# A change to a kernel

A Trainium2 kernel in raw Bass. Each change is traced through the code before it is run; then its result is given, and at the end why.

## The inputs

The reference program's inputs, by name, type and shape:

~~~text
x: float32 [3125, 64]
src: int32 [100000]
dst: int32 [100000]
edge_weight: float32 [100000]
L1_gnn_W_self: float32 [64, 64]
L1_gnn_b_self: float32 [64]
L1_gnn_W_neigh: float32 [64, 64]
L1_gnn_b_neigh: float32 [64]
L2_gnn_Wxz: float32 [3, 64, 64]
L2_gnn_bxz: float32 [64]
L2_gnn_Whz: float32 [3, 64, 64]
L2_gnn_bhz: float32 [64]
L2_gnn_Wxr: float32 [3, 64, 64]
L2_gnn_bxr: float32 [64]
L2_gnn_Whr: float32 [3, 64, 64]
L2_gnn_bhr: float32 [64]
L2_gnn_Wxh: float32 [3, 64, 64]
L2_gnn_bxh: float32 [64]
L2_gnn_Whh: float32 [3, 64, 64]
L2_gnn_bhh: float32 [64]
L3_gnn_qTrans: float32 [64, 64]
L3_gnn_kTrans: float32 [64, 64]
L3_gnn_vTrans: float32 [64, 64]
~~~

## The kernel

This version passes the check below. Parts that the changes do not touch are left out, as marked.

~~~python
import math
from contextlib import ExitStack
import concourse.bass as bass
from concourse import mybir
P = 128
N = 3125
D = 64
E = 100000
HEADS = 4
HD = D // HEADS
T = -(-N // P)
NR = T * P
LAST = N - (T - 1) * P
G = 10
GE = G * P
NG = -(-E // GE)
ECP = NG * G
# ... lines 18 to 20 left out
CHUNK_TILES = -(-ECP // P)
TAIL = 2
OWN_AT = [sum(G - i for i in range(j)) * P for j in range(G + 1)]
# ... lines 24 to 28 left out
assert NG % 2 and LOADS_FROM + LOAD_EVERY * (T - 1) <= NG
PAD = NR - 1
BANK = 512
CHUNKS = [(c, min(BANK, NR - c)) for c in range(0, NR, BANK)]
# ... lines 33 to 40 left out
SLOTS = 12
ROUNDS = (NG - 1) // SLOTS
# ... lines 43 to 57 left out
def rows_of(k):
    half = T * BANK // 2
    return [k["held"][0:NPART * HD, w * half:(w + 1) * half].bitcast(BF16).rearrange("p (h n) -> p h n", h=HEADS)
            for w in range(2)]
def place_rows(eng, k, parts_dram, side, n, placed):
    cols = slice(CHUNKS[n][0], sum(CHUNKS[n]))
    for i, part in enumerate((QPART, KPART)[side]):
        eng.dma_start(rows_of(k)[side][i * HD:(i + 1) * HD, :, cols],
                      parts_dram[part, side, :, :, cols].rearrange("h d n -> d h n")).then_inc(placed[n], 16)
def gnn_layers(nc, x, src, dst, edge_weight, W_self, b_self, W_neigh, b_neigh,
               Wxz, bxz, bhz, Wxh, bxh, bhh, qTrans, kTrans, vTrans, out):
    with ExitStack() as ctx:
# ... lines 70 to 76 stand in the diff
            "x": sb("x_nodes", [P, T, D], F32),
            "h": sb("h", [P, T, D], F32),
            "stat": sb("stat", [P, 3, T], F32),
            "acc": sb("acc", [P, T, D], F32),
            "held": sb("held", [P, T * BANK], F32),
            "ident": sb("ident", [P, P], F32),
            "deg_in": sb("deg_in", [P, T], F32),
            "deg_out": sb("deg_out", [P, T], F32),
            "w_self": sb("w_self", [D + 1, D], F32),
            "w_neigh": sb("w_neigh", [P, D], F32),
            "cheb0": sb("cheb0", [D + 1, 2 * D], F32),
            "cheb1": sb("cheb1", [P, 2 * D], F32),
            "cheb2": sb("cheb2", [P, 2 * D], F32),
            "qk": sb("qk", [D, 2 * D], F32),
            "v": sb("v", [D, D], F32),
        }
        parts_dram = nc.dram_tensor("parts_dram", [3, 2, HEADS, HD, NR], BF16, kind="Internal").ap()
# ... lines 94 to 100 stand in the diff
            attention_layer(nc, c, k, sb, counts_dram, parts_dram, rows_stored, q_placed, k_placed, out)
def tiles_of(n):
    c0, w = CHUNKS[n]
    return slice(c0 // P, (c0 + w) // P)
# ... lines 105 to 117 left out
def carver(area):
    used = [0]
    def take(shape, dt):
        view, used[0] = carve(area, used[0], shape, dt)
# ... lines 122 to 128 stand in the diff
        return c.enter_context(nc.semaphore(name))
    x, h, stat, acc = k["x"], k["h"], k["stat"], k["acc"]
    ring_area = sb("ring", [P, PIECES * 4 * PIECE * P], F32, c)
    kept_area = sb("resident", [P, 4 * 4 * PIECE * P], F32, c)
    scaled_area = sb("scaled", [P, 2 * T * D + 2 * BANK], F32, c)
    c_tile = sb("c_tile", [P, 2, T, P], F32, c)
    ZEROS = 2 * NR // 4
    raw = [P, CHUNK_TILES, P]
    take = carver(ring_area)
    src_i, dst_i, high_i = take(raw, I32), take(raw, I32), take(raw, I32)
    w_raw, keys_raw, low_raw, high_raw = [take(raw, F32) for _ in range(4)]
    keys, dst_row, dst_tile, w_e = [take([P, ECP], F32) for _ in range(4)]
    parts = take([P, ECP, 6], BF16)
    parts_g = take([P, 2, G, 6], BF16)
# ... lines 143 to 149 stand in the diff
    w_tile = k["held"][:, 2 * NR:3 * NR].rearrange("p (s c) -> p s c", c=P)
    zeros = acc[:].rearrange("p t f -> p (t f)")
    take = carver(k["held"][:, 3 * NR:4 * NR])
    deg_parts = take([P, T, T], F32)
# ... lines 154 to 159 stand in the diff
    ones_f, not_before, rows_iota = take([P, P], F32), take([P, P], F32), take([P, P], F32)
    tiles_iota, partition = take([P, T], F32), take([P, 1], F32)
    landed_count, group_less = take([P, 1], F32), take([P, 1], F32)
    extremes, group_extremes = take([P, 2, NG], F32), take([NG, 2], F32)
    uses, tile_uses = take([NG, 2, T], F32), take([T, 2], F32)
    schedule, load_at = take([1, 2, T], F32), take([1, T + 1], F32)
    zeroed_need, zero_need = take([1, NG], I32), take([1, T], I32)
    load_need, store_need = take([1, T], I32), take([1, T], I32)
    neigh_in, self_in = take([D, 2, D], F32), take([D, D], F32)
    bias_in, cheb2_in = take([D + 1, 3 * D], F32), take([D, 2 * D], F32)
    take = carver(scaled_area)
    xs, y_t = take([P, 2, T, D], F32), take([P, 2, BANK], F32)
    term = sb("term", [P, 4, 2 * D], F32, c)
    halves_sum = sb("halves_sum", [P, D], F32, c)
# ... lines 174 to 180 stand in the diff
    kept = kept_area[:].rearrange("p (q j s c) -> p q j s c", q=4, s=PIECE, c=P)
    spare = c_tile[:, 1].rearrange("p s c -> p (s c)")[:, 0:math.prod(piece)]
    resident = [[held[:, q] for q in range(PIECES)],
                [kept[:, q] for q in range(4)] + [spare.rearrange("p (j s c) -> p j s c", s=PIECE, c=P)]]
    h_t = c_tile[0:D + 1, 1].rearrange("p s c -> p (s c)")[:, math.prod(piece):math.prod(piece) + BANK]
    last = c_tile[:, 0]
    row_parts = xs[:, 0].rearrange("p t f -> p (t f)")[:, 0:3 * BANK].bitcast(BF16).rearrange(
        "p (b n c) -> p b n c", b=2, n=3)
# ... lines 189 to 198 stand in the diff
    SMOOTH, SAGE, CHEB1, CHEB2 = (0, 1, 2), 3, 4, 5
    pads_set, edges_landed = sem("pads_set"), sem("edges_landed")
    weights_landed = sem("weights_landed")
    zeros_ready, dummies_zeroed, tiles_zeroed = sem("zeros_ready"), sem("dummies_zeroed"), sem("tiles_zeroed")
# ... lines 203 to 215 stand in the diff
    body_landed, tail_landed = sem("body_landed"), sem("tail_landed")
    groups_landed, slots_free = sem("groups_landed"), sem("slots_free")
    scratch_read, counts_kept = sem("scratch_read"), sem("counts_kept")
    kept_out_stored, tail_stored, deg_summed = sem("kept_out_stored"), sem("tail_stored"), sem("deg_summed")
# ... lines 220 to 224 left out
    FILLED = CHUNK_TILES - 1
    LAST_ROWS = WHOLE_TILES - FILLED * P
    halves = (slice(0, PAIRS), slice(PAIRS, T))
# ... lines 228 to 248 left out
        earlier = len(FIRST_STREAMED) + (prop - 1) * len(STREAMED) if prop else 0
# ... lines 250 to 260 left out
    with nc.Block() as block:
        @block.sync
        def _(sp):
            for tile, dram, landed in ((src_i, src, edges_landed), (dst_i, dst, edges_landed),
                                       (w_raw, edge_weight, weights_landed)):
                sp.dma_start(tile[:, 0:FILLED], dram[0:FILLED * P * P].rearrange("(c t e) -> t c e", t=P, e=P)
                             ).then_inc(landed, 16)
            sp.wait_ge(pads_set, 3)
            for tile, dram, landed in ((src_i, src, edges_landed), (dst_i, dst, edges_landed),
                                       (w_raw, edge_weight, weights_landed)):
                sp.dma_start(tile[0:LAST_ROWS, FILLED],
# ... lines 272 to 289 stand in the diff
                     (self_in[:], W_self), (neigh_in[:, 0], W_neigh), (neigh_in[:, 1], W_neigh),
                     (k["qk"][:, 0:D], qTrans), (k["qk"][:, D:2 * D], kTrans), (k["v"][:], vTrans)]
            for g, w in enumerate((Wxz, Wxh)):
                cols = slice(g * D, (g + 1) * D)
                small += [(k["cheb0"][0:D, cols], w[0]), (cheb2_in[:, cols], w[2])]
                for half in range(2):
                    rows = slice(half * D, (half + 1) * D)
                    small += [(k["cheb1"][rows, cols], w[1]), (k["cheb2"][rows, cols], w[2])]
            for to, frm in small:
                sp.dma_start(to, frm).then_inc(small_landed, 16)
            row = slice(D, D + 1)
            for to, frm in ((k["w_self"][row, :], b_self), (bias_in[row, 0:D], b_neigh),
# ... lines 302 to 314 stand in the diff
            sp.wait_ge(scratch_read, 1)
            for prop in range(NPROP):
                dram = counts_dram if prop < SAGE else weights_dram
# ... lines 318 to 353 left out
        def _(act):
            act.wait_ge(zeros_ready, 1)
            act.wait_ge(edges_landed, 16 * 6)
            blocks = table[0:CELLS].rearrange("(t p c) two -> t p (c two)", p=P, c=NR)
            act.dma_start(table[CELLS:CELLS + GE].rearrange("(p j) two -> p (j two)", p=P),
                          zeros[:, 0:2 * G]).then_inc(dummies_zeroed, 16)
            def zero_tile(t):
                for quarter in range(4):
                    cols = slice(quarter * ZEROS, (quarter + 1) * ZEROS)
                    act.dma_start(blocks[bass.ds(t, 1), :, cols].rearrange("a p c -> (a p) c"), zeros
# ... lines 364 to 368 left out
            act.wait_ge(needs_ready, 4)
            with act.Fori(ZEROED_AHEAD, T) as t:
                start = act.value_load(zero_need[0:1, bass.ds(t, 1)], min_val=1, max_val=T)
                act.wait_ge(group_started, start)
                zero_tile(t)
            whole = table[0:CELLS].rearrange("(d p f) two -> d p (f two)", d=T, p=P)
            for done in (w_stored, *c_stored):
                act.sem_inc(done, 16)
            def load(t):
                need = act.value_load(load_need[0:1, bass.ds(t, 1)], min_val=1, max_val=NG)
                act.wait_ge(groups_landed, need)
                act.dma_start(cells[:].rearrange("p s c two -> p (s c two)"),
                              whole[bass.ds(t, 1)].rearrange("a p f -> (a p) f")).then_inc(cells_landed, 16)
            def split(t, b, n):
# ... lines 383 to 385 left out
                for s in range(T):
                    ins = nc.scalar.activation(w_tile[:, s], cells[:, s, :, 0], ACT.Copy,
                                               accum_out=deg_parts[:, s, bass.ds(t, 1)])
                ins.then_inc(w_split, 1)
                nc.scalar.copy(c_tile[:, b], cells[:, :, :, 1]).then_inc(c_split, 1)
            def store(t, b, at_need=True):
                if at_need:
                    start = act.value_load(store_need[0:1, bass.ds(t, 1)], min_val=1, max_val=NG)
                    act.wait_ge(groups_landed, start)
                for matrix, tile, done in ((counts_dram, c_tile[:, b], c_stored[b]), (weights_dram, w_tile, w_stored)):
                    act.dma_start(by_tile(matrix)[bass.ds(t, 1)].rearrange("a p f -> (a p) f"),
# ... lines 397 to 408 left out
            with act.Fori(0, T // 4 - 1) as q:
# ... lines 410 to 412 left out
            nc.scalar.copy(k["w_neigh"][:], turned[:, 0, 0:D]).then_inc(turned_copied, 1)
            nc.scalar.copy(k["w_self"][0:D, :], turned[0:D, 0, D:2 * D]).then_inc(turned_copied, 1)
# ... lines 415 to 431 left out
            act.wait_ge(groups_landed, NG)
# ... lines 433 to 435 left out
            act.dma_start(by_tile(counts_dram)[KEPT_OUT].rearrange("p (q f) -> p q f", q=PIECES),
                          ring[:, :, 3].rearrange("p q s c -> p q (s c)")).then_inc(kept_out_stored, 16)
            act.dma_start(by_tile(weights_dram)[KEPT_OUT], w_tile.rearrange("p s c -> p (s c)")
# ... lines 439 to 447 left out
            act.dma_start(by_tile(weights_dram)[T - 1], w_tile.rearrange("p s c -> p (s c)")).then_inc(w_stored, 16)
            act.wait_ge(counts_kept, 3)
            act.dma_start(by_tile(counts_dram)[T - 1], last.rearrange("p s c -> p (s c)")).then_inc(tail_stored, 16)
# ... lines 451 to 479 left out
            for prop in range(1, NPROP):
                for n, (c0, w) in enumerate(CHUNKS):
# ... lines 482 to 496 left out
                    nc.scalar.copy(y_t[:, g % 2, 0:w], banks[:, g % 2, 0:w]).then_inc(sums_read, 1)
# ... lines 498 to 504 left out
        def _(dve):
            steps = [0]
            def link(ins):
                steps[0] += 1
                ins.then_inc(dve_step, 1)
                dve.wait_ge(dve_step, steps[0])
            nc.vector.memset(src_i[:, FILLED], PAD).then_inc(pads_set, 1)
            nc.vector.memset(dst_i[:, FILLED], PAD).then_inc(pads_set, 1)
# ... lines 513 to 518 stand in the diff
            nc.vector.memset(masks[:, P:P + GE], 1.0).then_inc(masks_set, 1)
            link(nc.vector.memset(parts[:], 0.0))
            dve.wait_ge(edges_landed, 16 * 6)
            link(nc.vector.tensor_scalar(high_i[:], dst_i[:], P.bit_length() - 1, None, ALU.logical_shift_right))
            nc.vector.tensor_scalar(low_i[:], src_i[:], P - 1, None, ALU.bitwise_and)
            link(nc.vector.tensor_tensor(keys_raw[:], src_i[:], dst_i[:], ALU.add))
            link(nc.vector.scalar_tensor_tensor(keys_raw[:], high_i[:], float(TILE_CELLS - P), keys_raw[:],
                                                ALU.mult, ALU.add))
            nc.vector.scalar_tensor_tensor(keys_raw[:], low_i[:], float(NR - 1), keys_raw[:],
                                           ALU.mult, ALU.add).then_inc(keys_ready, 1)
# ... lines 529 to 531 left out
            def edges_of(to, banks, n):
                dve.wait_ge(edges_turned, n)
                nc.vector.tensor_copy(to[:], banks[:].rearrange("p a r -> p (a r)")[:, 0:ECP]).then_inc(edges_read, 1)
                dve.wait_ge(edges_read, n)
            edges_of(dst_tile, totals, 1)
            of_groups = dst_tile[:].rearrange("p (g j) -> p g j", j=G)
# ... lines 538 to 543 stand in the diff
            nc.vector.tensor_copy(row_numbers, rows_iota[:]).then_inc(masks_set, 1)
            dve.wait_ge(extremes_turned, 1)
            nc.vector.tensor_reduce(group_extremes[:, 0:1], turned[0:NG, 1, 0:P], AX.X, ALU.max)
            link(nc.vector.tensor_reduce(group_extremes[:, 1:2], turned[0:NG, 1, P:2 * P], AX.X, ALU.min))
            nc.vector.tensor_scalar(uses[:, 1], tiles_iota[0:NG, :], group_extremes[:, 0:1], group_less[0:NG, :],
                                    ALU.is_le, ALU.mult)
            nc.vector.tensor_scalar(uses[:, 0], tiles_iota[0:NG, :], group_extremes[:, 1:2], landed_count[0:NG, :],
                                    ALU.is_ge, ALU.mult).then_inc(extremes_ready, 1)
            edges_of(w_e, totals, 4)
# ... lines 553 to 555 left out
            nc.vector.tensor_scalar(zeroed_need[:], turned[0:1, 1, 0:NG], 1.0, None, ALU.add).then_inc(needs_ready, 1)
            nc.vector.tensor_reduce(tile_uses[:, 0:1], turned[0:T, 1, P:P + NG], AX.X, ALU.max)
            nc.vector.tensor_reduce(tile_uses[:, 1:2], turned[0:T, 1, 2 * P:2 * P + NG], AX.X, ALU.min
# ... lines 559 to 561 left out
            nc.vector.tensor_scalar(schedule[:, 0], tiles_iota[0:1, :], float(LOAD_EVERY), float(LOADS_FROM),
                                    ALU.mult, ALU.add)
            nc.vector.tensor_scalar(schedule[:, 1], tiles_iota[0:1, :], float(1 - ZEROED_AHEAD), None, ALU.add)
            link(nc.vector.memset(load_at[:, T:T + 1], float(NG)))
            dve.wait_ge(extremes_turned, 3)
            link(nc.vector.tensor_tensor(load_at[:, 0:T], turned[0:1, 1, 0:T], schedule[:, 0], ALU.max))
            nc.vector.tensor_copy(load_need[:], load_at[:, 0:T]).then_inc(needs_ready, 1)
            nc.vector.tensor_scalar(store_need[:], load_at[:, 1:T + 1], 1.0, float(NG), ALU.add, ALU.min
                                    ).then_inc(needs_ready, 1)
            nc.vector.scalar_tensor_tensor(zero_need[:], turned[0:1, 1, P:P + T], float(NG + 1), schedule[:, 1],
                                           ALU.add, ALU.min).then_inc(needs_ready, 1)
            nc.vector.tensor_copy(tile_numbers, tiles_iota[:]).then_inc(masks_set, 1)
            nc.vector.tensor_copy(parts[:, :, 2], w_e[:])
            nc.vector.memset(parts[:, 0:WHOLE_TILES, 3:4], 1.0)
            link(nc.vector.tensor_scalar(parts[:, WHOLE_TILES, 3:4], partition[:], float(REST), None, ALU.is_lt))
            dve.wait_ge(masks_set, 4)
# ... lines 578 to 591 stand in the diff
                nc.vector.tensor_tensor(keys_rel[:, b], keys[:, edges], dummy[:], ALU.subtract)
                nc.vector.tensor_tensor(is_row[:, b], row_numbers.unsqueeze(1).to_broadcast([P, G, P]),
                                        dst_row[:, edges].unsqueeze(2).to_broadcast([P, G, P]), ALU.is_equal)
                nc.vector.tensor_tensor(is_tile[:, b], tile_numbers.unsqueeze(1).to_broadcast([P, G, T]),
                                        dst_tile[:, edges].unsqueeze(2).to_broadcast([P, G, T]), ALU.is_equal
                                        ).then_inc(equal_ready, 1)
            def choose_cells(g, b, slot, final=False):
                dve.wait_ge(slots_free, g + 1)
                at = bass.ds(slot, 1)
# ... lines 601 to 606 stand in the diff
                if not final:
                    dve.wait_ge(totals_free, g + 3)
                    nc.vector.scalar_tensor_tensor(
                        carried[:], later[:, b, tail].unsqueeze(2).to_broadcast([P, TAIL, 2]), 1.0,
# ... lines 611 to 613 left out
                    nc.vector.tensor_tensor(later[:, b, tail], later[:, b, tail], later_tail[:, 1 - b], ALU.add
# ... lines 615 to 619 left out
                nc.vector.tensor_tensor(cell[:, at].rearrange("p a j -> p (a j)"), last_rel[:], dummy[:], ALU.add).then_inc(cells_ready, 1)
                if not final:
# ... lines 622 to 625 left out
                            ins.then_inc(carry_step, 1)
                            dve.wait_ge(carry_step, 5 * g + 2 * n + 2)
                            nc.vector.tensor_tensor(carried[:], carried[:], part, ALU.subtract).then_inc(carry_step, 1)
                            dve.wait_ge(carry_step, 5 * g + 2 * n + 3)
# ... lines 630 to 650 stand in the diff
            with dve.Fori(0, ROUNDS) as o:
                with dve.Fori(1, SLOTS // 2) as i:
# ... lines 653 to 661 stand in the diff
            layer_norm(nc, dve, link, x, h, centred_all, stat, var_ready_a, std_ready_a, 0)
            row = slice(D, D + 1)
            link(nc.vector.tensor_tensor(k["cheb0"][0:D, :], k["cheb0"][0:D, :], cheb2_in[:], ALU.subtract))
            link(nc.vector.tensor_scalar(k["cheb2"][:], k["cheb2"][:], 2.0, None, ALU.mult))
            link(nc.vector.tensor_tensor(k["w_self"][row, :], k["w_self"][row, :], bias_in[row, 0:D], ALU.add))
            link(nc.vector.tensor_tensor(k["cheb0"][row, :], k["cheb0"][row, :], bias_in[row, D:3 * D], ALU.add))
            def link(ins):
                post_steps[0] += 1
                ins.then_inc(post_step, 1)
                dve.wait_ge(post_step, post_steps[0])
            def per_node(n, ts, width=D):
                return scale[:, n, ts].unsqueeze(2).to_broadcast([P, ts.stop - ts.start, width])
            post_steps = [0]
            link(nc.vector.tensor_scalar(scale[:, CHEB], k["deg_in"][:], 0.0, None, ALU.is_gt))
# ... lines 676 to 681 left out
            nc.vector.tensor_tensor(halves_sum[:], k["ident"][:, 0:D], k["ident"][:, D:2 * D], ALU.add
                                    ).then_inc(consts_set, 1)
            link(nc.vector.tensor_tensor(scale[:, TWICE], scale[:, DINV], scale[:, DINV], ALU.mult))
            def sum_weights():
                dve.wait_ge(w_split, T + 1)
                nc.vector.tensor_reduce(k["deg_out"][:], deg_parts[:], AX.X, ALU.add).then_inc(deg_summed, 1)
                dve.wait_ge(c_stored[1], 16 * PAIRS)
                nc.vector.memset(h_t[D:D + 1, :], 1.0).then_inc(consts_set, 1)
            def scales_of_weights():
# ... lines 691 to 693 left out
                link(nc.vector.tensor_scalar(scale[:, INV], scale[:, ROOT], -1.0, 1.0, ALU.mult, ALU.add))
# ... lines 695 to 702 left out
            def copy_sums(n):
                w = CHUNKS[n][1]
                dve.wait_ge(sums_ready, n + 1)
                nc.vector.tensor_copy(y_t[:, n % 2, 0:w], banks[:, n % 2, 0:w]).then_inc(sums_read, 1)
# ... lines 707 to 717 left out
            def normalise(ts, tiles, number):
                shape = [P, tiles, D]
                cent = centred[:, 0:tiles]
                link(nc.vector.tensor_reduce(stat[:, 0, ts], x[:, ts], AX.X, ALU.add))
                link(nc.vector.scalar_tensor_tensor(cent, stat[:, 0, ts].unsqueeze(2).to_broadcast(shape), -1.0 / D,
                                                    x[:, ts], ALU.mult, ALU.add))
                link(nc.vector.tensor_tensor(h[:, ts], cent, cent, ALU.mult))
                link(nc.vector.tensor_reduce(stat[:, 1, ts], h[:, ts], AX.X, ALU.add))
                nc.vector.tensor_scalar(stat[:, 1, ts], stat[:, 1, ts], 1.0 / D, EPS, ALU.mult, ALU.add
# ... lines 727 to 729 left out
                link(nc.vector.scalar_tensor_tensor(h[:, ts], cent, 0.0, stat[:, 0, ts].unsqueeze(2).to_broadcast(shape),
# ... lines 731 to 748 left out
            for prop in range(NPROP):
                for n, (c0, w) in enumerate(CHUNKS):
# ... lines 751 to 768 left out
                    if prop in SMOOTH:
# ... lines 770 to 773 left out
                        link(nc.vector.tensor_tensor(acc[:, ts], acc[:, ts] if prop else h[:, ts], narrow, ALU.add))
                        if prop == 2:
                            link(nc.vector.scalar_tensor_tensor(x[:, ts], acc[:, ts], 0.25, x[:, ts], ALU.mult, ALU.add))
                            normalise(ts, tiles, n)
                            nc.vector.tensor_copy(following, h[:, ts]).then_inc(xs_ready, 1)
                    elif prop == SAGE:
# ... lines 780 to 783 left out
                        link(nc.vector.tensor_tensor(x[:, ts], x[:, ts], narrow, ALU.add))
                        dve.wait_ge(side_filled, m + 1)
                        nc.vector.tensor_tensor(x[:, ts], side, x[:, ts], ALU.add).then_inc(side_read, 1)
# ... lines 787 to 789 left out
                    elif prop == CHEB1:
# ... lines 791 to 797 left out
                        for f, part in enumerate(gates):
                            cols = slice(f * D, f * D + D)
                            ins = nc.vector.tensor_tensor(part[:, ts], side[:, :, cols], term[:, 0:tiles, cols], ALU.add)
                        ins.then_inc(side_read, 1)
                        dve.wait_ge(side_read, m + 1)
                    else:
# ... lines 804 to 806 left out
                        for f, part in enumerate(gates):
                            ins = nc.vector.tensor_tensor(part[:, ts], part[:, ts], term[:, 0:tiles, f * D:f * D + D],
                                                          ALU.add)
# ... lines 810 to 812 left out
                        link(nc.vector.tensor_tensor(x[:, ts], x[:, ts], narrow, ALU.add))
# ... lines 814 to 819 left out
        def _(pe):
            pe.wait_ge(pool_step, 2)
            def turn_edges(tile, banks):
                for n in range(CHUNK_TILES):
                    ins = nc.tensor.transpose(banks[:, n // 4, n % 4 * P:(n % 4 + 1) * P], tile[:, n], k["ident"][:])
                ins.then_inc(edges_turned, 1)
            pe.wait_ge(raw_ready, 1)
            turn_edges(high_raw, totals)
            pe.wait_ge(keys_ready, 1)
            turn_edges(keys_raw, turned)
            pe.wait_ge(raw_ready, 2)
            pe.wait_ge(edges_read, 1)
            turn_edges(low_raw, totals)
            pe.wait_ge(edges_read, 2)
            pe.wait_ge(extremes_ready, 1)
            nc.tensor.transpose(turned[0:NG, 1, 0:P], extremes[:, 0], k["ident"][:])
            nc.tensor.transpose(turned[0:NG, 1, P:2 * P], extremes[:, 1], k["ident"][:]).then_inc(extremes_turned, 1)
            pe.wait_ge(weights_landed, 16 * 3)
            pe.wait_ge(edges_read, 3)
            turn_edges(w_raw, totals)
            pe.wait_ge(extremes_ready, 2)
            nc.tensor.matmul(turned[0:1, 1, 0:NG], group_extremes[:, 0:1], k["ident"][0:NG, 0:NG], start=True, stop=True)
            for n in range(2):
                ins = nc.tensor.transpose(turned[0:T, 1, (n + 1) * P:(n + 1) * P + NG], uses[:, n],
                                          k["ident"][0:NG, 0:NG])
            ins.then_inc(extremes_turned, 1)
            pe.wait_ge(extremes_ready, 3)
            pe.wait_ge(needs_ready, 1)
            for n in range(2):
                ins = nc.tensor.matmul(turned[0:1, 1, n * P:n * P + T], tile_uses[:, n:n + 1], k["ident"][0:T, 0:T],
# ... lines 850 to 860 stand in the diff
                    sums = totals[:, b, 8 * m:8 * m + 6]
                    for j in range(m + 1):
                        at = OWN_AT[j] + (m - j) * P
# ... lines 864 to 870 stand in the diff
                    for m in range(G):
                        for i in range(TAIL):
                            ins = nc.tensor.matmul(totals[:, b, 8 * m:8 * m + 6], equal_tail[:, b, i, m * P:(m + 1) * P],
# ... lines 874 to 883 stand in the diff
            def turn_h(prop, n):
                m, ts = side_number(prop, n), tiles_of(n)
                if m:
                    pe.wait_ge(side_copied, m)
                pe.wait_ge(xs_ready, NC * prop + n + 1)
                for j, t in enumerate(range(ts.start, ts.stop)):
                    ins = nc.tensor.transpose(TURN[:, j * P:(j + 1) * P], h[:, t], k["ident"][:])
                ins.then_inc(side_turned, 1)
            def beside(prop, n):
# ... lines 893 to 897 left out
                for j in range(ts.stop - ts.start):
                    ins = nc.tensor.matmul(SIDES[m % 2][:, j * width:(j + 1) * width], h_t[:, j * P:(j + 1) * P], rhs[:],
                                           start=True, stop=True, skip_group_check=True)
                ins.then_inc(side_filled, 1)
            def by_nodes(prop, n):
# ... lines 903 to 911 left out
                for to, width, rhs in terms:
                    for j in range(ts.stop - ts.start):
                        ins = nc.tensor.matmul(to[:, j * width:(j + 1) * width], y_t[:, g % 2, j * P:(j + 1) * P],
                                               rhs[:], start=True, stop=True, skip_group_check=True)
                ins.then_inc(post_filled, 1)
            def turn_next(n):
# ... lines 918 to 923 left out
                for j, t in enumerate(range(ts.start, ts.stop)):
                    ins = nc.tensor.transpose(TURN[:, j * P:(j + 1) * P], h[:, t], k["ident"][:])
                ins.then_inc(h_turned, 1)
            def project(n):
# ... lines 928 to 934 left out
                for j in range(tiles):
                    ins = nc.tensor.matmul(VALUES[n % 2][:, j * D:(j + 1) * D], h_t[0:D, j * P:(j + 1) * P], k["v"][:],
                                           start=True, stop=True, skip_group_check=True)
                ins.then_inc(values_made, 1)
            for prop in range(NPROP):
                for n, (c0, w) in enumerate(CHUNKS):
# ... lines 941 to 947 left out
                    for s in range(T):
# ... lines 949 to 963 left out
                        if n == 0 and s * P % BANK == 0:
                            pe.wait_ge(xs_ready, NC * prop + s * P // BANK + 1)
                        at = (g + s) % 2 * D
                        sums = banks[at:at + D, g % 2, 0:w].rearrange("p (j c) -> p j c", c=P)
                        ins = nc.tensor.matmul(sums, xs[:, prop % 2, s], rows, start=s < 2, stop=True,
                                               skip_group_check=True)
# ... lines 970 to 994 left out
        def _(pool):
            pool.wait_ge(dve_step, 1)
            nc.gpsimd.affine_select(out=k["ident"][:], in_=ones_f[:], compare_op=ALU.is_equal, fill=0.0, base=0,
# ... lines 998 to 1006 left out
            nc.gpsimd.iota(group_less[:], pattern=[[1, 1]], base=-NG, channel_multiplier=1,
                           allow_small_or_imprecise_dtypes=True).then_inc(pool_step, 1)
            nc.gpsimd.iota(dummy[:], pattern=[[P, G]], base=CELLS, channel_multiplier=1,
# ... lines 1010 to 1012 left out
            pool.wait_ge(needs_ready, 4)
            pool.wait_ge(dummies_zeroed, 16)
            def scatter(slot, columns, landed):
                for j in columns:
                    nc.gpsimd.indirect_dma_start(
                        out=table, out_offset=bass.IndirectOffsetOnAxis(ap=cell[:, slot, j:j + 1], axis=0),
                        in_=amount[:, slot, j, :], in_offset=None, compute_op=ALU.add).then_inc(landed, 16)
            BODY = G - TAIL
            def begin(g):
                pool.wait_ge(cells_ready, g + 1)
                pool.sem_inc(group_started, 1)
                need = pool.value_load(zeroed_need[0:1, bass.ds(g, 1)], min_val=1, max_val=T)
                pool.wait_ge(tiles_zeroed, need)
            def previous_landed(g):
                pool.wait_ge(tail_landed, 16 * TAIL * g)
                pool.sem_inc(groups_landed, 1)
                pool.sem_inc(slots_free, 1)
            def group(g, slot):
# ... lines 1031 to 1033 left out
                scatter(slot, range(TAIL), body_landed)
                previous_landed(g)
                scatter(slot, range(TAIL, BODY), body_landed)
                scatter(slot, range(BODY, G), tail_landed)
            begin(0)
            pool.sem_inc(group_taken, 1)
            scatter(SLOTS - 1, range(BODY), body_landed)
            scatter(SLOTS - 1, range(BODY, G), tail_landed)
            with pool.Fori(0, ROUNDS) as o:
                for slot in range(SLOTS):
                    group(SLOTS * o + 1 + slot, slot)
            for g in range(SLOTS * ROUNDS + 1, NG - 1):
                group(g, (g - 1) % SLOTS)
            rest = EDGE_TILES - (NG - 1) * G
            begin(NG - 1)
            pool.wait_ge(body_landed, 16 * BODY * (NG - 1))
            pool.sem_inc(group_taken, 1)
            scatter((NG - 2) % SLOTS, range(rest), body_landed)
            previous_landed(NG - 1)
            pool.wait_ge(body_landed, 16 * (BODY * (NG - 1) + rest))
            pool.sem_inc(groups_landed, 1)
            pool.wait_ge(sums_ready, NC * CHEB2 + KEPT[0] + 1)
            for n, (c0, w) in enumerate(CHUNKS):
                cols = slice(c0, c0 + w)
# ... lines 1058 to 1065 left out
def layer_norm(nc, dve, link, x, h, centred, stat, var_ready, std_ready, layer):
    whole = [P, T, D]
    link(nc.vector.tensor_reduce(stat[:, 0], x[:], AX.X, ALU.add))
    link(nc.vector.scalar_tensor_tensor(centred[:], stat[:, 0].unsqueeze(2).to_broadcast(whole), -1.0 / D, x[:],
                                        ALU.mult, ALU.add))
    link(nc.vector.tensor_tensor(h[:], centred[:], centred[:], ALU.mult))
    link(nc.vector.tensor_reduce(stat[:, 1], h[:], AX.X, ALU.add))
    nc.vector.tensor_scalar(stat[:, 1], stat[:, 1], 1.0 / D, EPS, ALU.mult, ALU.add).then_inc(var_ready, 1)
    dve.wait_ge(std_ready, layer + 1)
    link(nc.vector.reciprocal(stat[:, 0], stat[:, 2]))
    link(nc.vector.scalar_tensor_tensor(h[:], centred[:], 0.0, stat[:, 0].unsqueeze(2).to_broadcast(whole),
                                        ALU.max, ALU.mult))
def attention_layer(nc, c, k, sb, counts_dram, parts_dram, rows_stored, q_placed, k_placed, out):
    def sem(name):
        return c.enter_context(nc.semaphore(name))
    x, values = k["x"], k["acc"]
    stat, tmp = k["stat"], sb("tmp_d", [P, T, D], F32, c)
    q6, k6 = rows_of(k)
    v_tile = sb("v_tile", [P, RING, HEADS * VW], F32, c)
    count = sb("count", [P, RING, 4, P], F32, c)
    att = sb("att", [P, RING, HEADS, BANK], F32, c)
    shift = sb("shift", [P, 1], F32, c)
    o_t = sb("o_t", [P, NR], F32, c)
    den = sb("den", [P, T, HEADS], F32, c)
    zero_row = sb("zero_row_d", [1, BANK], BF16, c)
    banks = c.enter_context(nc.psum_tensor("banks_d", [P, 8, BANK], F32))
    flat = banks[:].rearrange("p a b -> p (a b)")
    scores, acc, count_t = banks[:, 0:4], banks[:, 4], [banks[:, n] for n in (5, 6, 7)]
# ... lines 1094 to 1105 left out
    out_parts = (slice(0, 4 * (T // 8)), slice(4 * (T // 8), T))
    SC = T // 4
    USES = T // RING
    def over_tiles(eng, c_reg, body):
        with eng.Fori(0, T // RING) as i:
# ... lines 1111 to 1113 left out
    def columns(width):
        return BANK if width == 4 else N_SCORED - SC * BANK
    def over_chunks(eng, chunk):
        with eng.Fori(0, SC) as ci:
            chunk(ci, 4)
        chunk(SC, T - 4 * SC)
    pairs = (slice(0, 2), slice(2, 4))
    LOOPED = (T - 2) // RING * RING
    with nc.Block() as block:
        @block.sync
        def _(sp):
            def load(ci, width, t):
                rows = by_tile(counts_dram)[t].rearrange("p (s c) -> p s c", c=P)[:, bass.ds(4 * ci, width)]
# ... lines 1127 to 1137 left out
            with sp.Fori(1, SC) as ci:
# ... lines 1139 to 1142 left out
            for f, ts in enumerate(out_parts):
                sp.wait_ge(out_ready, f + 1)
                full = slice(ts.start, min(ts.stop, T - 1))
# ... lines 1146 to 1150 left out
        def _(act):
# ... lines 1152 to 1156 left out
            def chunk(ci, width):
                W = columns(width)
                def exps(t, j, n, u):
# ... lines 1160 to 1164 left out
                    nc.scalar.copy(by_head[:, j, :, 0:HD],
                                   values[:, bass.ds(t, 1)].rearrange("p a (h f) -> p (a h) f", h=HEADS)
# ... lines 1167 to 1170 left out
        def _(dve):
            steps = [0]
            def link(ins):
                steps[0] += 1
                ins.then_inc(dve_step, 1)
                dve.wait_ge(dve_step, steps[0])
# ... lines 1177 to 1180 left out
            def weigher(ci, width):
# ... lines 1182 to 1192 left out
                def read_acc():
                    dve.wait_ge(acc_full, ci + 1)
                    nc.vector.tensor_copy(o_t[:, bass.ds(ci * BANK, W)], acc[:, 0:W]).then_inc(acc_read, 1)
# ... lines 1196 to 1214 left out
            for f, ts in enumerate(out_parts):
# ... lines 1216 to 1223 left out
                nc.vector.tensor_tensor(tmp[:, ts], tmp[:, ts], x[:, ts], ALU.add).then_inc(out_ready, 1)
# ... lines 1225 to 1242 left out
        def _(pe):
# ... lines 1244 to 1248 left out
            def steps(ci, width, first=False):
# ... lines 1250 to 1262 left out
                        ins = nc.tensor.transpose(count_t[j % 3][:, s * P:(s + 1) * P], count[:, j, s, :], k["ident"][:])
# ... lines 1264 to 1276 left out
                def tiles():
                    pe.wait_ge(acc_read, ci + 1)
                    nc.tensor.matmul(acc[:, 0:W], zero_row[:, 0:P], zero_row[:, 0:W], start=True, stop=False,
                                     skip_group_check=True)
                    if first:
                        for t in range(2, T):
                            if t * P % BANK == 0:
                                pe.wait_ge(k_placed[t * P // BANK], 16 * NPART)
# ... lines 1285 to 1316 left out
                    ins = nc.tensor.transpose(flat[:, t * P:(t + 1) * P], o_t[:, t * P:(t + 1) * P], k["ident"][:])
# ... lines 1318 to 1336 left out
~~~

## The check

Each version is built for the chip and then run in the instruction-level simulator with its race detector on. The run must end, and the outputs must be finite and agree with the reference within bounds. A version can fail by a data race, a semaphore race, a deadlock, NaN or inf, wrong values, a read of memory that it has not written, or a refusal by the build. The simulator fills memory that was never written with NaN and refuses most reads of bytes that still belong to an earlier tile.

## Change 1, to the kernel above

~~~diff
--- before.py
+++ after.py
@@ -70,7 +70,6 @@
         def sb(name, shape, dt, c=ctx):
             return c.enter_context(nc.sbuf_tensor(name, shape, dt))
         table = nc.dram_tensor("table", [CELLS + GE, 2], F32, kind="Internal").ap()
-        keys_dram = nc.dram_tensor("keys_dram", [NG, GE], F32, kind="Internal").ap()
         weights_dram = nc.dram_tensor("weights_dram", [NR * NR], F32, kind="Internal").ap()
         counts_dram = nc.dram_tensor("counts_dram", [NR * NR], F32, kind="Internal").ap()
         k = {
@@ -94,7 +93,7 @@
         rows_stored, q_placed, k_placed = [[ctx.enter_context(nc.semaphore(f"{name}{n}")) for n in range(len(CHUNKS))]
                                            for name in ("rows_stored", "q_placed", "k_placed")]
         with ExitStack() as c:
-            tables_and_products(nc, c, k, sb, table, keys_dram, weights_dram, counts_dram, x, src, dst, edge_weight,
+            tables_and_products(nc, c, k, sb, table, weights_dram, counts_dram, x, src, dst, edge_weight,
                                 W_self, b_self, W_neigh, b_neigh, Wxz, bxz, bhz, Wxh, bxh, bhh, qTrans, kTrans, vTrans,
                                 parts_dram, rows_stored, q_placed, k_placed)
         with ExitStack() as c:
@@ -122,7 +121,7 @@
         assert used[0] <= area.shape[1]
         return view
     return take
-def tables_and_products(nc, c, k, sb, table, keys_dram, weights_dram, counts_dram, x_in, src, dst, edge_weight,
+def tables_and_products(nc, c, k, sb, table, weights_dram, counts_dram, x_in, src, dst, edge_weight,
                         W_self, b_self, W_neigh, b_neigh, Wxz, bxz, bhz, Wxh, bxh, bhh, qTrans, kTrans, vTrans,
                         parts_dram, rows_stored, q_placed, k_placed):
     def sem(name):
@@ -143,7 +142,8 @@
     low_i = take(raw, I32)
     take = carver(kept_area)
     equal = [take([P, OWN_AT[G]], BF16) for b in range(2)]
-    key_row = take([P, 2, GE], F32)
+    masks = take([P, P + GE], F32)
+    centred_words = take([P, T * D], F32)
     take = carver(scaled_area)
     equal_tail, is_row = take([P, 2, TAIL, GE], BF16), take([P, 2, G, P], BF16)
     cells = k["held"][:, 0:2 * NR].rearrange("p (s c two) -> p s c two", c=P, two=2)
@@ -154,6 +154,7 @@
     cell, amount = take([P, SLOTS, G], U32), take([P, SLOTS, G, 2], F32)
     is_tile = take([P, 2, G, T], BF16)
     dummy, keys_rel = take([P, G], F32), take([P, 2, G], F32)
+    keys_now = take([P, 2, G], F32)
     carried, carried_parts = take([P, TAIL, 2], F32), take([P, TAIL, 2, 3], BF16)
     later, later_tail, last_rel = take([P, 2, G], F32), take([P, 2, TAIL], F32), take([P, G], F32)
     ones_bf, zero_bf = take([P, P], BF16), take([1, P], BF16)
@@ -174,7 +175,7 @@
     gates = (acc, h)
     centred = term[:, :, D:2 * D]
     rest = term[:].rearrange("p t f -> p (t f)")
-    centred_all = key_row[:].rearrange("p b r -> p (b r)")[:, 0:T * D].rearrange("p (t f) -> p t f", f=D)
+    centred_all = centred_words.rearrange("p (t f) -> p t f", f=D)
     piece = [4, PIECE, P]
     ring = ring_area[:].rearrange("p (q j s c) -> p q j s c", q=PIECES, s=PIECE, c=P)
     held = k["held"][:].rearrange("p (q j s c) -> p q j s c", q=PIECES, s=PIECE, c=P)
@@ -189,10 +190,12 @@
     clipped, scale = sb("deg_clipped", [P, 2, T], F32, c), sb("scale", [P, 7, T], F32, c)
     DINV, DIS, NDIS, INV, ROOT, TWICE, CHEB = range(7)
     banks = c.enter_context(nc.psum_tensor("banks", [P, 8, BANK], F32))
-    masks = banks[:, 0:3].rearrange("p a c -> p (a c)")
-    totals, turned, degrees = banks[:, 3:5], banks[:, 5:7], banks[:, 7]
+    key_row = [banks[:, 3 * b:3 * b + 3].rearrange("p a c -> p (a c)")[:, 0:GE] for b in range(2)]
+    numbers = banks[:, 2, GE - 2 * BANK:]
+    totals, turned = banks[:, 6:8], banks[:, 4:6]
+    in_degrees = slice(8 * G, 8 * G + T)
     own_mask, all_mask = masks[:, 0:GE], masks[:, P:P + GE]
-    row_numbers, tile_numbers = masks[:, P + GE:2 * P + GE], turned[:, 1, 3 * P:3 * P + T]
+    row_numbers, tile_numbers = numbers[:, 0:P], numbers[:, P:P + T]
     NEAR, WIDE, TURN, SIDES = banks[:, 2], banks[:, 4], banks[0:D, 6], (banks[:, 7], banks[:, 3])
     PROJECTED, VALUES = (banks[:, 2], banks[:, 5]), (banks[:, 7], banks[:, 3])
     NC = len(CHUNKS)
@@ -203,13 +206,13 @@
     quarter_zeroed = sem("quarter_zeroed")
     small_cleared, small_landed = sem("small_cleared"), sem("small_landed")
     dve_step, pool_step, turned_copied = sem("dve_step"), sem("pool_step"), sem("turned_copied")
-    keys_ready, keys_stored = sem("keys_ready"), sem("keys_stored")
+    keys_ready = sem("keys_ready")
     raw_ready, edges_turned, edges_read = sem("raw_ready"), sem("edges_turned"), sem("edges_read")
     extremes_ready, extremes_turned = sem("extremes_ready"), sem("extremes_turned")
     needs_ready, group_started, group_taken = sem("needs_ready"), sem("group_started"), sem("group_taken")
-    row_landed = [sem(f"row_landed{b}") for b in range(2)]
+    row_ready, first_keys = sem("row_ready"), sem("first_keys")
     masks_set, compared, tail_compared = sem("masks_set"), sem("compared"), sem("tail_compared")
-    equal_ready = sem("equal_ready")
+    equal_ready, degrees_added = sem("equal_ready"), sem("degrees_added")
     totals_ready, totals_free = sem("totals_ready"), sem("totals_free")
     later_added, last_found = sem("later_added"), sem("last_found")
     cells_ready, carry_step, carry_ready = sem("cells_ready"), sem("carry_step"), sem("carry_ready")
@@ -272,18 +275,6 @@
                              dram[FILLED * P * P:WHOLE_TILES * P].rearrange("(t e) -> t e", e=P)).then_inc(landed, 16)
                 sp.dma_start(tile[LAST_ROWS:LAST_ROWS + 1, FILLED, 0:REST],
                              dram[WHOLE_TILES * P:E].rearrange("(a e) -> a e", a=1)).then_inc(landed, 16)
-            sp.wait_ge(keys_ready, 1)
-            flat_keys = keys_dram.rearrange("g r -> (g r)")
-            sp.dma_start(flat_keys[0:FILLED * P * P].rearrange("(c t e) -> t c e", t=P, e=P), keys_raw[:, 0:FILLED]
-                         ).then_inc(keys_stored, 16)
-            sp.dma_start(flat_keys[FILLED * P * P:ECP * P].rearrange("(t e) -> t e", e=P),
-                         keys_raw[0:ECP - FILLED * P, FILLED]).then_inc(keys_stored, 16)
-            sp.wait_ge(keys_stored, 32)
-            def load_row(g, b):
-                sp.dma_start(key_row[:, b, :], keys_dram[bass.ds(g, 1), :].to_broadcast([P, GE])
-                             ).then_inc(row_landed[b], 16)
-            for b in range(2):
-                load_row(b, b)
             sp.wait_ge(small_cleared, 3)
             small = [(k["x"][:, 0:T - 1, :], x_in[0:(T - 1) * P].rearrange("(t p) f -> p t f", p=P)),
                      (k["x"][0:LAST, T - 1, :], x_in[(T - 1) * P:N]),
@@ -302,13 +293,6 @@
                             (k["cheb0"][row, 0:D], bxz), (bias_in[row, D:2 * D], bhz),
                             (k["cheb0"][row, D:2 * D], bxh), (bias_in[row, 2 * D:3 * D], bhh)):
                 sp.dma_start(to, frm.rearrange("(a f) -> a f", a=1)).then_inc(small_landed, 16)
-            def next_row(g, b):
-                sp.wait_ge(compared, g - 1)
-                load_row(g, b)
-            with sp.Fori(1, NG // 2) as i:
-                for b in range(2):
-                    next_row(2 * i + b, b)
-            next_row(NG - 1, 0)
             def tiles_stored(last_tile):
                 for t in (last_tile - 1, last_tile):
                     sp.wait_ge(c_stored[t % 2], 16 * (t // 2 + 2))
@@ -513,6 +497,7 @@
             nc.vector.memset(w_raw[:, FILLED], 0.0).then_inc(pads_set, 1)
             nc.vector.memset(zeros, 0.0).then_inc(zeros_ready, 1)
             link(nc.vector.memset(ones_f[:], 1.0))
+            nc.vector.memset(k["deg_in"][:], 0.0)
             nc.vector.memset(k["x"][:, T - 1, :], 0.0).then_inc(small_cleared, 1)
             nc.vector.memset(ones_bf[:], 1.0).then_inc(small_cleared, 1)
             nc.vector.memset(zero_bf[:], 0.0).then_inc(small_cleared, 1)
@@ -538,6 +523,7 @@
             nc.vector.tensor_reduce(extremes[:, 0], of_groups, AX.X, ALU.max)
             nc.vector.tensor_reduce(extremes[:, 1], of_groups, AX.X, ALU.min).then_inc(extremes_ready, 1)
             edges_of(keys, turned, 2)
+            nc.vector.tensor_copy(keys_now[:].rearrange("p b j -> p (b j)"), keys[:, 0:2 * G]).then_inc(first_keys, 1)
             edges_of(dst_row, totals, 3)
             dve.wait_ge(pool_step, 8)
             nc.vector.tensor_copy(masks[:, 0:P], not_before[:]).then_inc(masks_set, 1)
@@ -578,14 +564,16 @@
             def compare_tail(g, b):
                 for i in range(TAIL):
                     ins = nc.vector.scalar_tensor_tensor(
-                        equal_tail[:, b, i, :], key_row[:, b, :], keys[:, bass.ds(g * G - TAIL + i, 1)], all_mask,
+                        equal_tail[:, b, i, :], key_row[b], keys[:, bass.ds(g * G - TAIL + i, 1)], all_mask,
                         ALU.is_equal, ALU.mult, accum_out=later_tail[:, b, i:i + 1])
                 ins.then_inc(tail_compared, 1)
-            def compare_own(g, b):
+            def compare_own(g, b, more=True):
                 for j in range(G):
                     ins = nc.vector.scalar_tensor_tensor(
-                        equal[b][:, OWN_AT[j]:OWN_AT[j + 1]], key_row[:, b, j * P:GE], keys[:, bass.ds(g * G + j, 1)],
+                        equal[b][:, OWN_AT[j]:OWN_AT[j + 1]], key_row[b][:, j * P:GE], keys[:, bass.ds(g * G + j, 1)],
                         own_mask[:, 0:GE - j * P], ALU.is_equal, ALU.mult, accum_out=later[:, b, j:j + 1])
+                if more:
+                    ins = nc.vector.tensor_copy(keys_now[:, b], keys[:, bass.ds((g + 2) * G, G)])
                 ins.then_inc(compared, 1)
                 edges = bass.ds(g * G, G)
                 nc.vector.tensor_copy(parts_g[:, b], parts[:, edges, :])
@@ -601,6 +589,8 @@
                 sums_of = amount[:, at].rearrange("p a j two -> p (a j) two")
                 dve.wait_ge(totals_ready, g + 1)
                 sums = totals[:, b, 0:8 * G].rearrange("p (j c) -> p j c", c=8)[:, :, 0:6]
+                nc.vector.tensor_tensor(k["deg_in"][:], k["deg_in"][:], totals[:, b, in_degrees], ALU.add
+                                        ).then_inc(degrees_added, 1)
                 nc.vector.tensor_reduce(sums_of, sums.rearrange("p j (two n) -> p j two n", n=3), AX.X, ALU.add
                                         ).then_inc(totals_free, 1)
                 tail = slice(G - TAIL, G)
@@ -630,21 +620,21 @@
                     ins.then_inc(carry_ready, 1)
             dve.sem_inc(totals_free, 2)
             dve.sem_inc(slots_free, SLOTS)
-            dve.wait_ge(row_landed[0], 16)
+            dve.wait_ge(row_ready, 1)
             compare_own(0, 0)
-            dve.wait_ge(row_landed[1], 16)
+            dve.wait_ge(row_ready, 2)
             compare_tail(1, 1)
             choose_cells(0, 0, SLOTS - 1)
             compare_own(1, 1)
-            def next_group(g, b, n, slot):
-                dve.wait_ge(row_landed[b], 16 * n + 16)
+            def next_group(g, b, slot, more=True):
+                dve.wait_ge(row_ready, g + 1)
                 compare_tail(g, b)
-                compare_own(g, b)
+                compare_own(g, b, more)
                 choose_cells(g - 1, 1 - b, slot)
-            def next_pair(i, slots):
-                next_group(2 * i + 1, 1, i, slots[0])
-                next_group(2 * i + 2, 0, i + 1, slots[1])
-            dve.wait_ge(row_landed[0], 32)
+            def next_pair(i, slots, more=True):
+                next_group(2 * i + 1, 1, slots[0], more)
+                next_group(2 * i + 2, 0, slots[1], more)
+            dve.wait_ge(row_ready, 3)
             compare_tail(2, 0)
             compare_own(2, 0)
             choose_cells(1, 1, 0)
@@ -653,9 +643,9 @@
                     next_pair(SLOTS // 2 * o + i, (2 * i - 1, 2 * i))
                 next_pair(SLOTS // 2 * (o + 1), (SLOTS - 1, 0))
             for i in range(SLOTS // 2 * ROUNDS + 1, NG // 2):
-                next_pair(i, [(2 * i + n - 1) % SLOTS for n in range(2)])
+                next_pair(i, [(2 * i + n - 1) % SLOTS for n in range(2)], more=i < NG // 2 - 1)
             choose_cells(NG - 1, 0, (NG - 2) % SLOTS, final=True)
-            link(nc.vector.tensor_copy(k["deg_in"][:], degrees[:, 0:T]))
+            dve.wait_ge(degrees_added, NG)
             dve.sem_inc(scratch_read, 1)
             nc.vector.tensor_scalar(clipped[:, 0], k["deg_in"][:], 1.0, None, ALU.max).then_inc(deg_ready, 1)
             dve.wait_ge(small_landed, 16 * SMALL)
@@ -850,11 +840,10 @@
                                        start=True, stop=True, skip_group_check=True)
             ins.then_inc(extremes_turned, 1)
             pe.wait_ge(small_cleared, 3)
-            nc.tensor.matmul(degrees[:, 0:T], zero_bf[:], zero_bf[:, 0:T], start=True, stop=False, skip_group_check=True)
             pe.wait_ge(edges_read, 4)
             def add_up(g, b, carry=True):
                 pe.wait_ge(totals_free, g + 1)
-                nc.tensor.matmul(totals[:, b, 0:8 * G], zero_bf[:], zero_bf[:, 0:8 * G], start=True, stop=False,
+                nc.tensor.matmul(totals[:, b, 0:in_degrees.stop], zero_bf[:], zero_bf[:, 0:in_degrees.stop], start=True, stop=False,
                                  skip_group_check=True)
                 pe.wait_ge(equal_ready, g + 1)
                 for m in range(G):
@@ -864,7 +853,7 @@
                         nc.tensor.matmul(sums, equal[b][:, at:at + P], parts_g[:, b, j, :], start=False,
                                          stop=True, skip_group_check=True)
                 for j in range(G):
-                    ins = nc.tensor.matmul(degrees[:, 0:T], is_row[:, b, j, :], is_tile[:, b, j, :], start=False,
+                    ins = nc.tensor.matmul(totals[:, b, in_degrees], is_row[:, b, j, :], is_tile[:, b, j, :], start=False,
                                            stop=True, skip_group_check=True)
                 if carry:
                     pe.wait_ge(carry_ready, g)
@@ -874,10 +863,27 @@
                                                    carried_parts[:, i].rearrange("p two n -> p (two n)"), start=False,
                                                    stop=True, skip_group_check=True)
                 ins.then_inc(totals_ready, 1)
+            def make_row(g, b):
+                for j in range(G):
+                    ins = nc.tensor.transpose(key_row[b][:, j * P:(j + 1) * P],
+                                              keys_now[:, b, j:j + 1].to_broadcast([P, P]), k["ident"][:])
+                ins.then_inc(row_ready, 1)
+            pe.wait_ge(first_keys, 1)
+            make_row(0, 0)
+            pe.wait_ge(needs_ready, 4)
+            make_row(1, 1)
+            pe.wait_ge(compared, 1)
+            make_row(2, 0)
             add_up(0, 0, carry=False)
-            with pe.Fori(0, NG // 2) as i:
-                add_up(2 * i + 1, 1)
-                add_up(2 * i + 2, 0)
+            def next_add_up(g, b):
+                pe.wait_ge(compared, g + 1)
+                make_row(g + 2, b)
+                add_up(g, b)
+            with pe.Fori(0, NG // 2 - 1) as i:
+                next_add_up(2 * i + 1, 1)
+                next_add_up(2 * i + 2, 0)
+            add_up(NG - 2, 1)
+            add_up(NG - 1, 0)
             pe.wait_ge(small_landed, 16 * SMALL)
             nc.tensor.transpose(turned[:, 0, 0:D], neigh_in[:].rearrange("p a f -> p (a f)"), k["ident"][0:D, 0:D])
             nc.tensor.transpose(turned[0:D, 0, D:2 * D], self_in[:], k["ident"][0:D, 0:D]).then_inc(turned_ready, 1)
~~~

### Trace

1. Hunks in order.
- `keys_dram` is dropped from the declarations, the call and the signature.
- `key_row` leaves `kept_area`; `masks` [P, P+GE] and `centred_words` enter it. `keys_now` [P,2,G] is added in `held`. `centred_all` views `centred_words`.
- PSUM map: `key_row[b]` is banks 3b..3b+2, columns 0:1280. `numbers` is bank 2, columns 256:512. `totals` is banks 6,7 and `turned` is banks 4,5. `in_degrees` is 80:105.
- Semaphores: `keys_stored` and `row_landed` go; `row_ready`, `first_keys` and `degrees_added` come.
- SP: the key store and the row loads go, with their waits.
- DVE: memset of `deg_in`, first fill of `keys_now`, compares read PSUM `key_row`, refill of `keys_now`, in-degree add, waits on `row_ready`, `more` flag, final wait on `degrees_added`.
- PE: the `degrees` opener goes, the zero matmul widens to 105 columns, degree matmuls go to `totals`, `make_row` is added, the loop is recut.

2. Sizes. GE = 1280, NG = 79, ECP = 790, T = 25, NR = 3200, ROUNDS = 6, `OWN_AT[G]` = 55·128 = 7040. `equal` takes 2·3520 = 7040 words. The carve grows from 7040+2560 = 9600 words to 7040+1408+1600 = 10048. `kept_area` holds 2048·PIECE words. PIECE is not printed, but `held` [P, 12800] is viewed as PIECES·4·PIECE·128, so PIECES·PIECE = 25. `spare` takes 512·PIECE of 3200 words plus BANK for `h_t`, so PIECE ≤ 5, and 9600 must already fit, so PIECE = 5 and the area is 10240 words. 10048 fits with 192 words over; the rounding in `carve` is left out. `keys_now` adds 20 words to a 3200-word slice, a small growth.

3. Operand legality. `compare_own` and `compare_tail` now take `key_row[b]` from PSUM and the masks from SBUF. The Trainium skill, page "PSUM — Partial Sum Buffer", allows a VectorE instruction at most one tensor input from PSUM, and here there is one. The `deg_in` add has one PSUM input too. Each `make_row` transpose writes 128 fp32 columns at j·128, inside one bank (j = 0..3, 4..7, 8..9). The widened zero matmul reads `zero_bf[:, 0:105]` of 128 columns. The transpose input `keys_now[:, b, j:j + 1].to_broadcast([P, P])` has a free step of 0; the Trainium skill does not say whether TensorE accepts that, so a refusal stays possible.

4. First writes. `keys_now` is filled from `keys[:, 0:20]` after `edges_of(keys, turned, 2)`, which ends in `dve.wait_ge(edges_read, n)`; PE waits on `first_keys`. `masks` is written in columns 0:128 and 128:1408 and `masks_set` ≥ 4 precedes the compares. The `deg_in` memset has no increment of its own; many `link` waits on later DVE instructions lie before the first add, so the gap is long.

5. Aliasing with `turned`. `key_row[1]` covers banks 3,4,5, which include `turned`. `make_row(1, 1)` follows `pe.wait_ge(needs_ready, 4)`. The last DVE read of `turned`, the `zero_need` instruction, gives the fourth increment. `tile_numbers` has left `turned`. That overlap is closed. After the loop, PE writes `turned[:, 0]` in bank 4 after `add_up(78, 0)`, whose `equal_ready` ≥ 79 follows the last read of `key_row[1]` in group 77.

6. Row handoff. `compared` reaches g+1 after `compare_own(g)`. `next_add_up(g, b)` waits for g+1, then writes row g+2 into `key_row[b]`; `compare_tail(g)` and the ten compares of g come earlier on DVE, and `keys_now[:, b]` carries the increment itself. The loop has 38 trips, g = 1..76, rows 3..78; with rows 0,1,2 the total of `row_ready` is 79, which matches the wait g+1 at g = 78. The refill of `keys_now[:, b]` at group g overwrites what row g read, covered by `row_ready` ≥ g+1. `more` is false for i = 38 (g = 77, 78); g = 76 reads `keys[:, 780:790]`, in bounds. No cycle appears: DVE group g+1 needs row g+1, made in PE's step g−1.

7. Degrees. `totals[:, b, 80:105]` is zeroed with `start=True` each group, then ten matmuls add. The DVE add precedes the `tensor_reduce` that raises `totals_free`, so the next zeroing follows it on the FIFO queue. Successive adds to `deg_in` are separated by the `carry_step` waits. 79 calls give `degrees_added` = 79 = NG. The sum over groups equals the old running total.

8. Suspicion: does `numbers` share bank 2 with a PE write that nothing orders? `key_row[0]` columns 1024:1280 are bank 2, columns 0:256, written by `make_row` at j = 8, 9. `row_numbers` is bank 2, 256:384, and `tile_numbers` is 384:409. All span 128 partitions. The bytes are disjoint, but the same page on PSUM states that two engines on one bank and quadrant collide even at different addresses, with wrong reads, dropped writes and status 1004.

9. First trip. PE runs `make_row(0, 0)` after `first_keys` ≥ 1, `small_cleared` ≥ 3, `edges_read` ≥ 4 and its own wait on `needs_ready` ≥ 1. On DVE, `tensor_copy(row_numbers, rows_iota[:])` comes before `edges_of(w_e, totals, 4)`, so it precedes PE. `tensor_copy(tile_numbers, tiles_iota[:])` comes after the fourth `needs_ready` increment. PE has not waited for `masks_set`, and DVE does not wait on `row_ready` until later. A DVE write and a PE write to bank 2 are therefore unordered. DVE must first pass `extremes_turned` ≥ 3 and four small instructions while PE issues ten transposes, so they are close in time.

10. Second meeting. In `compare_own(0, 0)`, `compared` is raised by the `keys_now` copy. DVE then issues `parts_g`, `keys_rel`, and the `is_row` and `is_tile` instructions, which read `row_numbers` and `tile_numbers` from bank 2; `is_row` streams 1280 elements per partition. PE, released by `compared` ≥ 1, runs `make_row(2, 0)` at once, and its ninth and tenth transposes write bank 2. The wait that would order them, `pe.wait_ge(equal_ready, g + 1)`, stands in `add_up`, after `make_row`. Eight short transposes against a read of over a microsecond puts the write inside the read.

11. Middle and last trips. At g = 40, `next_add_up(40, 0)` waits `compared` ≥ 41 and writes row 42 while DVE builds `is_row` of group 40. At g = 76 row 78 does likewise. For odd g the write goes to banks 3..5 while DVE reads bank 2, with no conflict. The overlap thus recurs on all 39 even groups from 0 to 76.

12. Weighing. Space, counts, first writes and deadlock close. The zero-step transpose operand could be refused at build, which is possible but not shown by any printed line. The bank 2 conflict between PE's `make_row` and DVE's accesses to `numbers` has no ordering wait on any schedule and recurs 39 times. The remaining doubt is whether the detector flags disjoint columns of one bank; the check lists bank conflicts as races. The forecast is a data race on PSUM bank 2, met at `make_row(0, 0)` or at latest `make_row(2, 0)`.

Verdict before the run: it fails with a data race (chance of passing: 17 in 100).

### Result

The version failed with a data race.

~~~text
PsumBankConflict: PSUM bank conflict (core 0): DVE WRITE(banks) and the earlier PE WRITE(banks) both use PSUM bank 2, partitions 0-31, and nothing orders them: the earlier instruction is PE instruction #45 and engine DVE is only synchronized with PE instructions through #35.
Prior Instruction I-3789 :  PE Matmult out=[dt.float32@banks_set+1152:[[4096, 128], [1, 128]]] in=[dt.float32@ident_set:[[128, 128], [1, 128]], dt.float32@held_set+10874:[[12800, 128], [0, 128]]] start_tensor_calc=True stop_tensor_calc=True is_transpose=True tile_size=(128, 128) tile_position=(0, 0)  update:S[row_ready]++1
Current Instruction I-1951 : DVE TensorCopy out=[dt.float32@banks_set+1408:[[4096, 128], [1, 25]]] in=[dt.float32@held_set+11441:[[12800, 128], [1, 25]]]  update:S[masks_set]++1
~~~

## Trying a fix

Step 9: PE #45, the tenth `make_row(0, 0)` transpose, writes bank 2 at 1152; DVE, synchronised through #35, writes `tile_numbers` at 1408. Odd groups read `numbers` beside even-row writes too, so an earlier `equal_ready` wait falls short. The iotas in `held` already hold both tables.

~~~diff
--- before.py
+++ after.py
@@ -192,9 +192,8 @@
     banks = c.enter_context(nc.psum_tensor("banks", [P, 8, BANK], F32))
     key_row = [banks[:, 3 * b:3 * b + 3].rearrange("p a c -> p (a c)")[:, 0:GE] for b in range(2)]
-    numbers = banks[:, 2, GE - 2 * BANK:]
     totals, turned = banks[:, 6:8], banks[:, 4:6]
     in_degrees = slice(8 * G, 8 * G + T)
     own_mask, all_mask = masks[:, 0:GE], masks[:, P:P + GE]
-    row_numbers, tile_numbers = numbers[:, 0:P], numbers[:, P:P + T]
+    row_numbers, tile_numbers = rows_iota[:], tiles_iota[:]
     NEAR, WIDE, TURN, SIDES = banks[:, 2], banks[:, 4], banks[0:D, 6], (banks[:, 7], banks[:, 3])
     PROJECTED, VALUES = (banks[:, 2], banks[:, 5]), (banks[:, 7], banks[:, 3])
@@ -528,5 +527,4 @@
             dve.wait_ge(pool_step, 8)
             nc.vector.tensor_copy(masks[:, 0:P], not_before[:]).then_inc(masks_set, 1)
-            nc.vector.tensor_copy(row_numbers, rows_iota[:]).then_inc(masks_set, 1)
             dve.wait_ge(extremes_turned, 1)
             nc.vector.tensor_reduce(group_extremes[:, 0:1], turned[0:NG, 1, 0:P], AX.X, ALU.max)
@@ -557,9 +555,8 @@
             nc.vector.scalar_tensor_tensor(zero_need[:], turned[0:1, 1, P:P + T], float(NG + 1), schedule[:, 1],
                                            ALU.add, ALU.min).then_inc(needs_ready, 1)
-            nc.vector.tensor_copy(tile_numbers, tiles_iota[:]).then_inc(masks_set, 1)
             nc.vector.tensor_copy(parts[:, :, 2], w_e[:])
             nc.vector.memset(parts[:, 0:WHOLE_TILES, 3:4], 1.0)
             link(nc.vector.tensor_scalar(parts[:, WHOLE_TILES, 3:4], partition[:], float(REST), None, ALU.is_lt))
-            dve.wait_ge(masks_set, 4)
+            dve.wait_ge(masks_set, 2)
             def compare_tail(g, b):
                 for i in range(TAIL):
~~~

DVE now touches bank 2 only for `key_row[0]`, guarded by `row_ready` and `compared`. The iotas sit beside the loop's scratch and are ready after `pool_step` 8; two increments remain for `masks_set`, and no space is added. The risks are a left-out reuse of the iotas, and a second fault in the later phases, where `turned` moved to bank 4 and `centred_words` moved within `kept_area`. Passing is more likely than not. Chance of passing: 80 in 100.

The patched version passed the check.

The patched lines leave neither table in PSUM bank 2, and the check finds no other fault; the patch was not run on a chip. The Pool writes that fill the iotas, and the absence of a reuse of their bytes before the last group has read them, rest on left-out lines and on the pass. The patch adds no wait and gives up keeping the two tables in PSUM. Two wordings need correction. "Odd groups" holds from group 3, since group 1 was already ordered through `totals_ready`. "DVE now touches bank 2 only for `key_row[0]`" holds for the grouping phase, since `NEAR` is bank 2 too; its uses stand on left-out lines.

## Why change 1 failed

The Trainium skill, page "PSUM — Partial Sum Buffer", gives the rule: two engines may not be in one bank and quadrant together, even at disjoint columns. A chip is harmed when they overlap: status 1004, the DVE write mostly dropped (not run). Before the change `key_row` was in SBUF, so PE wrote no row beside `row_numbers`, and `tile_numbers` lay in `turned[:, 1]`, filled behind `extremes_turned` ≥ 3.

The trace in hindsight. Steps 8 and 9 decided it and named the reported pair. Step 11's "For odd g ... with no conflict" and step 12's "recurs 39 times" undercount. An odd group g waits only for `row_ready` ≥ g+1, so its reads of bank 2 are also unordered with `make_row(g + 1, 0)`. By the code that holds for g = 3..77, 38 groups, giving 77 in all. No run reported these pairs one by one. The runs settle that the build accepts the zero-step operand, that the simulator computes with it correctly, and that the carve fits; the chip's handling of that operand stays open. Step 12's "the check lists bank conflicts as races" is false: the check names data races and no bank conflicts, and the result shows that they are reported so. Step 2 inferred PIECE = 5 from printed views, since its definition is left out, step 7 leaned on partly printed `carry_step` waits, and step 10's timing was an estimate.

To carry over. When a change parks a small constant in the spare columns of a PSUM bank that TensorE rewrites, list every access by another engine to that bank in the quadrants that TensorE writes, the one-time fill included. Find a wait that orders each against both the previous and the next TensorE write to the bank, or keep the constant in SBUF.
